# A change to a kernel

A Trainium2 kernel in Tile for eight cores. Each change is traced through the code before it is run; then its result is given, and at the end why.

## The inputs

From the reference program:

~~~python
kernel_name = 'mk_macaron_d1_jaxref_r4_27bbfe'
~~~

The reference program's inputs, by name, type and shape, before any split over the cores:

~~~text
L0_attn_hidden_states: bfloat16 [2, 1024, 512]
L0_attn_Wq: bfloat16 [512, 1024]
L0_attn_Wk: bfloat16 [512, 1024]
L0_attn_Wv: bfloat16 [512, 2048]
L0_attn_Wg: bfloat16 [512, 2048]
L0_attn_Ws: bfloat16 [512, 1024]
L0_attn_Wo: bfloat16 [2048, 512]
L0_attn_g_norm_weight: bfloat16 [128]
L0_ffn_w_router: bfloat16 [2, 512]
L0_ffn_w_fc: bfloat16 [2, 2048, 512]
L0_ffn_w_proj: bfloat16 [2, 512, 2048]
~~~

## The kernel

This version passes the check below.

~~~python
from concourse import mybir
import concourse.bass as bass
F32 = mybir.dt.float32
BF = mybir.dt.bfloat16
I32 = mybir.dt.int32
CAP = 160
AF = mybir.ActivationFunctionType
ALU = mybir.AluOpType
AX = mybir.AxisListType
CORES = ("core_a", "core_b", "hbm")
GROUPS = [list(range(8))]
def input_shard_spec():
    return {
        "L0_attn_hidden_states": ("core_a", None, None),
        "L0_attn_Wq": (None, CORES),
        "L0_attn_Wk": (None, CORES),
        "L0_attn_Wv": (None, CORES),
        "L0_attn_Wg": (None, CORES),
        "L0_attn_Ws": (None, CORES),
    }
def kernel(tc, ins, outs):
    nc = tc.nc
    PS = bass.MemoryType.PSUM
    x_d = ins["L0_attn_hidden_states"]
    out_d = outs[0]
    with (
        tc.sbuf_pool(name="const", bufs=1) as const,
        tc.sbuf_pool(name="wts", bufs=1) as wts,
        tc.sbuf_pool(name="acts", bufs=1) as acts,
        tc.sbuf_pool(name="small", bufs=3) as small,
    ):
        x_sb = acts.tile([128, 2, 512], BF, name="x_sb")
        me = nc.scalar.partition_id()
        x_v = x_d[0, :, :].rearrange("(t q p) d -> q p t d", t=2, q=4)
        nc.scalar.dma_start(out=x_sb[:], in_=x_v[bass.ds(me % 4, 1), :, :, :].rearrange("o p t d -> (o p) t d"))
        wr = const.tile([128, 2, 512], BF, name="wr")
        nc.scalar.dma_start(out=wr[:], in_=ins["L0_ffn_w_router"][:, :].flatten().unsqueeze(0).broadcast_to([128, 1024]).rearrange("p (e d) -> p e d", e=2))
        wfc = [wts.tile([128, 4, 2048], BF, name=f"wfc{e}") for e in range(2)]
        wpj = [wts.tile([128, 16, 512], BF, name=f"wpj{e}") for e in range(2)]
        for e, lo, n in ((0, 0, 512), (0, 512, 512), (0, 1024, 1024), (1, 0, 1024), (1, 1024, 1024)):
            nc.sync.dma_start_transpose(wfc[e][:, :, lo:lo + n], ins["L0_ffn_w_fc"][e, lo:lo + n, :])
        for e, dh, lo, n in ((0, 0, 0, 2048), (1, 0, 0, 2048), (0, 1, 0, 2048), (1, 1, 0, 1024), (1, 1, 1024, 1024)):
            nc.sync.dma_start_transpose(wpj[e][:, lo // 128:(lo + n) // 128, dh * 256:dh * 256 + 256], ins["L0_ffn_w_proj"][e, dh * 256:dh * 256 + 256, lo:lo + n])
        gw_b = const.tile([128, 1], BF, name="gw_b")
        nc.scalar.dma_start(out=gw_b[:], in_=ins["L0_attn_g_norm_weight"][:].unsqueeze(1))
        wA = wts.tile([128, 4, 896], BF, name="wA")
        for nm, lo, w in (("Ws", 512, 128), ("Wq", 768, 128), ("Wk", 640, 128), ("Wv", 0, 256), ("Wg", 256, 256)):
            nc.sync.dma_start(out=wA[:, :, lo:lo + w], in_=ins["L0_attn_" + nm][:, :].rearrange("(k p) c -> p k c", p=128))
        wo = wts.tile([128, 16, 512], BF, name="wo")
        nc.sync.dma_start(out=wo[:], in_=ins["L0_attn_Wo"][:, :].rearrange("(k p) c -> p k c", p=128))
        ident = const.tile([128, 128], BF, name="ident")
        ones = const.tile([128, 128], BF, name="ones")
        tri = const.tile([128, 128], BF, name="tri")
        zeros = const.tile([128, 512], BF, name="zeros")
        nc.gpsimd.memset(zeros[:], 0.0)
        mhalf = const.tile([128, 8], F32, name="mhalf")
        nc.vector.memset(ones[:], 1.0)
        nc.vector.memset(mhalf[:], -0.5)
        nc.gpsimd.affine_select(out=tri[:], in_=ones[:], pattern=[[1, 128]], compare_op=ALU.is_ge, fill=0.0, base=0, channel_multiplier=-1)
        nc.gpsimd.affine_select(out=ident[:], in_=tri[:], pattern=[[-1, 128]], compare_op=ALU.is_ge, fill=0.0, base=0, channel_multiplier=1)
        bds = [const.tile([128, 2, 2, 192], BF, name=f"bd{i}") for i in range(2)]
        for t_ in bds:
            nc.gpsimd.memset(t_[:], 0.0)
        mask4 = const.tile([128, 4, 128], BF, name="mask4")
        gw = const.tile([128, 1], F32, name="gw")
        wdiff = const.tile([128, 512], F32, name="wdiff")
        def late_constants():
            for i in range(4):
                nc.gpsimd.tensor_copy(mask4[:, i, :], tri[:])
            nc.gpsimd.tensor_scalar(out=gw[:], in0=gw_b[:], scalar1=0.5, scalar2=None, op0=ALU.mult)
        iota = const.tile([128, 256], BF, name="iota")
        itok = const.tile([128, 2, 2], F32, name="itok")
        wsum = const.tile([128, 1], F32, name="wsum")
        nc.gpsimd.iota(iota[:], pattern=[[1, 256]], base=0, channel_multiplier=0, allow_small_or_imprecise_dtypes=True)
        nc.gpsimd.iota(itok[:, :, 0], pattern=[[128, 2]], base=0, channel_multiplier=1, allow_small_or_imprecise_dtypes=True)
        nc.vector.tensor_scalar(out=itok[:, :, 1], in0=itok[:, :, 0], scalar1=-1.0, scalar2=-768.0, op0=ALU.mult, op1=ALU.add)
        late_constants()
        xnT = [acts.tile([128, 4, 128], BF, name=f"xnT{t}") for t in range(2)]
        mv = acts.tile([128, 2, 2], F32, name="mv")
        nb = acts.tile([128, 2], F32, name="nb")
        rs = acts.tile([128, 2], F32, name="rs")
        dl = acts.tile([128, 2], F32, name="dl")
        dc = acts.tile([128, 2], F32, name="dc")
        m1 = acts.tile([128, 2], BF, name="m1")
        xn = acts.tile([128, 2, 512], BF, name="xn")
        junk = acts.tile([128, 512], BF, name="junk")
        x1 = acts.tile([128, 2, 512], F32, name="x1")
        x2 = acts.tile([128, 2, 512], F32, name="x2")
        def rsqrt(out, in_, n):
            nc.gpsimd.tensor_tensor(out=out, in0=in_, in1=mhalf[:, 0:n], op=ALU.pow)
        def stats(src, t):
            st = small.tile([128, 6], F32, name="st")
            nc.vector.bn_stats(out=st[:], in_=src[:, t, :])
            nc.vector.bn_aggr(out=mv[:, t, :], in_=st[:])
            nc.vector.tensor_scalar(out=nb[:, t:t + 1], in0=mv[:, t, 1:2], scalar1=1e-5, scalar2=None, op0=ALU.add)
            rsqrt(rs[:, t:t + 1], nb[:, t:t + 1], 1)
        def layernorm_T(src, t, psum):
            stats(src, t)
            nc.vector.tensor_scalar(out=xn[:, t, :], in0=src[:, t, :], scalar1=mv[:, t, 0:1], scalar2=rs[:, t:t + 1], op0=ALU.subtract, op1=ALU.mult)
            tp = psum.tile([128, 4, 128], BF, name="tp")
            for k in range(4):
                nc.tensor.transpose(tp[:, k, :], xn[:, t, k * 128:(k + 1) * 128], ident[:])
            if t == 0:
                nc.scalar.copy(xnT[t][:], tp[:])
            else:
                nc.vector.tensor_copy(xnT[t][:], tp[:])
        def route(src, t):
            stats(src, t)
            nc.vector.tensor_tensor_reduce(out=junk[:], in0=src[:, t, :], in1=wdiff[:], scale=1.0, scalar=0.0, op0=ALU.mult, op1=ALU.add, accum_out=dl[:, t:t + 1])
            nc.vector.scalar_tensor_tensor(out=dc[:, t:t + 1], in0=mv[:, t, 0:1], scalar=wsum[:], in1=dl[:, t:t + 1], op0=ALU.mult, op1=ALU.subtract)
            nc.vector.tensor_scalar(out=m1[:, t:t + 1], in0=dc[:, t:t + 1], scalar1=0.0, scalar2=None, op0=ALU.is_lt)
            nc.vector.scalar_tensor_tensor(out=nb[:, t:t + 1], in0=mv[:, t, 0:1], scalar=-1.0, in1=rs[:, t:t + 1], op0=ALU.mult, op1=ALU.mult)
            nc.scalar.activation(xn[:, t, :], src[:, t, :], AF.Identity, scale=rs[:, t:t + 1], bias=nb[:, t:t + 1])
        def ffn(src, dst, done):
            with (
                tc.psum_pool(name="ffn_acc", bufs=1) as pacc,
                tc.sbuf_pool(name="ffn_sb", bufs=2) as fsb,
                tc.sbuf_pool(name="ffn_one", bufs=1) as f1,
            ):
                yT = [pacc.tile([128, 2, 256], F32, name=f"yT{h}") for h in range(2)]
                P = f1.tile([128, 2, 256], BF, name="P")
                PT = f1.tile([128, 2, 256], BF, name="PT")
                pos = f1.tile([128, 2, 3], F32, name="pos")
                cf = f1.tile([128, 2], F32, name="cf")
                over = f1.tile([128, 1], I32, name="over")
                xs = [f1.tile([128, 4, CAP], BF, name=f"xs{e}") for e in range(2)]
                los = (0, 256 - CAP)
                t1 = f1.tile([128, 2], F32, name="t1")
                t2 = f1.tile([128, 1], F32, name="t2")
                def gather_cols(pool, sel, e, lo, n, dstT, act):
                    for t in range(2):
                        nc.vector.tensor_scalar(out=sel[:, t, 0:n], in0=iota[:, lo:lo + n], scalar1=pos[:, t, e:e + 1], scalar2=None, op0=ALU.is_equal)
                    xp = pool.tile([128, 4, 256], F32, name="hp")
                    for k in range(4):
                        for t in range(2):
                            nc.tensor.matmul(xp[:, k, 0:n], xn[:, t, k * 128:(k + 1) * 128], sel[:, t, 0:n], start=(t == 0), stop=(t == 1))
                    if act:
                        nc.scalar.copy(dstT[:, :, 0:n], xp[:, :, 0:n])
                    else:
                        nc.vector.tensor_copy(dstT[:, :, 0:n], xp[:, :, 0:n])
                def up(pool, sb, xs, e, s, n, a):
                    hp = pool.tile([128, 4, 256], F32, name="hp")
                    for m in range(4):
                        for k in range(4):
                            nc.tensor.matmul(hp[:, m, 0:n], wfc[e][:, k, bass.ds(s * 512 + m * 128, 128)], xs[:, k, 0:n], start=(k == 0), stop=(k == 3))
                    hl = sb.tile([128, 4, n], BF, name="hl")
                    h2 = sb.tile([128, 4, n], BF, name="h2")
                    for q in range(2):
                        o = slice(2 * q, 2 * q + 2)
                        nc.scalar.activation(hl[:, o, :], hp[:, o, 0:n], AF.Relu)
                        nc.vector.tensor_add(h2[:, o, :], hp[:, o, 0:n], hl[:, o, :])
                        nc.vector.tensor_mul(a[:, o, :], h2[:, o, :], h2[:, o, :])
                def down(a, e, s, lo, n, half, last=False):
                    for m in range(4):
                        for k in range(2):
                            d = half * 256 + k * 128
                            nc.tensor.matmul(yT[half][:, k, lo:lo + n], wpj[e][:, bass.ds(s * 4 + m, 1), d:d + 128].rearrange("p o d -> p (o d)"), a[:, m, :], start=False, stop=(last and m == 3), skip_group_check=True)
                with (
                    tc.psum_pool(name="ffn_h", bufs=2) as ph,
                    tc.psum_pool(name="ffn_tp", bufs=1) as ptp,
                ):
                    for h in range(2):
                        nc.tensor.matmul(yT[h][:].rearrange("p k s -> p (k s)"), zeros[:, 0:128], zeros[:], start=True, stop=False, skip_group_check=True)
                    cp = ptp.tile([128, 4], F32, name="cp")
                    nc.tensor.matmul(cp[:, 2:3], ones[:], m1[:, 0:1], start=True, stop=False)
                    nc.tensor.matmul(cp[:, 2:3], ones[:], m1[:, 1:2], start=False, stop=True)
                    nc.tensor.matmul(cp[:, 0:1], tri[:], m1[:, 0:1], start=True, stop=True)
                    nc.tensor.matmul(cp[:, 1:2], tri[:], m1[:, 1:2], start=True, stop=False)
                    nc.tensor.matmul(cp[:, 1:2], ones[:], m1[:, 0:1], start=False, stop=True)
                    nc.vector.tensor_scalar(out=t2[:], in0=cp[:, 2:3], scalar1=-128.0, scalar2=None, op0=ALU.add)
                    nc.vector.tensor_mul(t2[:], t2[:], t2[:])
                    nc.vector.tensor_scalar(out=over[:], in0=t2[:], scalar1=float((CAP - 128) ** 2) + 0.5, scalar2=None, op0=ALU.is_gt)
                    nc.vector.tensor_sub(pos[:, :, 2], itok[:, :, 0], cp[:, 0:2])
                    nc.vector.scalar_tensor_tensor(out=pos[:, :, 0], in0=m1[:], scalar=1024.0, in1=pos[:, :, 2], op0=ALU.mult, op1=ALU.add)
                    nc.vector.tensor_mul(t1[:], m1[:], itok[:, :, 1])
                    nc.vector.scalar_tensor_tensor(out=pos[:, :, 1], in0=t1[:], scalar=1024.0, in1=pos[:, :, 2], op0=ALU.add, op1=ALU.add)
                    for e in range(2):
                        sel = fsb.tile([128, 2, CAP], BF, name="sel")
                        gather_cols(ph, sel, e, los[e], CAP, xs[e], e == 0)
                    nc.vector.tensor_tensor(out=pos[:, :, 2], in0=pos[:, :, 0], in1=pos[:, :, 1], op=ALU.min)
                    for t in range(2):
                        nc.vector.tensor_scalar(out=P[:, t, :], in0=iota[:], scalar1=pos[:, t, 2:3], scalar2=None, op0=ALU.is_equal)
                    pt = ptp.tile([128, 2, 256], BF, name="pt")
                    for j in range(2):
                        for t in range(2):
                            nc.tensor.transpose(pt[:, j, t * 128:(t + 1) * 128], P[:, t, j * 128:(j + 1) * 128], ident[:])
                    nc.vector.tensor_copy(PT[:], pt[:])
                    ab = small.tile([128, 2], F32, name="ab")
                    en = small.tile([128, 2], F32, name="en")
                    nc.vector.scalar_tensor_tensor(out=ab[:], in0=dc[:], scalar=-1.0, in1=dc[:], op0=ALU.mult, op1=ALU.min)
                    nc.vector.tensor_mul(ab[:], ab[:], rs[:])
                    nc.scalar.activation(en[:], ab[:], AF.Exp)
                    nc.vector.tensor_scalar(out=cf[:], in0=en[:], scalar1=1.0, scalar2=8.0, op0=ALU.add, op1=ALU.mult)
                    nc.vector.reciprocal(cf[:], cf[:])
                    ov = nc.values_load(over[0:1, 0:1], min_val=0, max_val=1, skip_runtime_bounds_check_because="a comparison gives 0 or 1")
                with tc.If(ov > 0):
                    REST = 256 - CAP
                    with (
                        tc.psum_pool(name="ffr_h", bufs=2) as phr,
                        tc.sbuf_pool(name="ffr_sb", bufs=2) as rsb,
                        tc.sbuf_pool(name="ffr_one", bufs=1) as r1,
                    ):
                        xr = r1.tile([128, 4, REST], BF, name="xr")
                        for e, lo in ((0, CAP), (1, 0)):
                            selr = rsb.tile([128, 2, REST], BF, name="selr")
                            gather_cols(phr, selr, e, lo, REST, xr, True)
                            with tc.For_i(0, 4) as s:
                                ar = rsb.tile([128, 4, REST], BF, name="ar")
                                up(phr, rsb, xr, e, s, REST, ar)
                                for h in range(2):
                                    down(ar, e, s, lo, REST, h)
                a_all = f1.tile([128, 2, 16, CAP], BF, name="a_all")
                with tc.manual_schedule(engines={mybir.EngineType.PE}):
                    with tc.psum_pool(name="ffn_h2", bufs=2) as ph:
                        for e in range(2):
                            for s in range(4):
                                up(ph, fsb, xs[e], e, s, CAP, a_all[:, e, 4 * s:4 * s + 4, :])
                    with tc.psum_pool(name="ffn_y", bufs=1) as py:
                        ysT = [f1.tile([128, 2, 256], BF, name=f"ysT{h}") for h in range(2)]
                        ys = [f1.tile([128, 2, 256], BF, name=f"ys{h}") for h in range(2)]
                        for h in range(2):
                            for e in range(2):
                                for s in range(4):
                                    down(a_all[:, e, 4 * s:4 * s + 4, :], e, s, los[e], CAP, h, e == 1 and s == 3)
                        for h in range(2):
                            for k in range(2):
                                (nc.scalar.copy if k == 0 else nc.vector.tensor_copy)(ysT[h][:, k, :], yT[h][:, k, :])
                            yp = py.tile([128, 2, 256], BF, name=f"yp{h}")
                            for k in range(2):
                                for j in range(2):
                                    nc.tensor.transpose(yp[:, j, k * 128:(k + 1) * 128], ysT[h][:, k, j * 128:(j + 1) * 128], ident[:])
                            nc.scalar.copy(ys[h][:], yp[:])
                            yo = py.tile([128, 2, 256], F32, name=f"yo{h}")
                            for t in range(2):
                                for j in range(2):
                                    nc.tensor.matmul(yo[:, t, :], PT[:, j, t * 128:(t + 1) * 128], ys[h][:, j, :], start=(j == 0), stop=(j == 1))
                                nc.vector.scalar_tensor_tensor(out=dst(t, h), in0=yo[:, t, :], scalar=cf[:, t:t + 1], in1=src[:, t, h * 256:h * 256 + 256], op0=ALU.mult, op1=ALU.add)
                            done(h, py)
        def attention(att, xg, oT, a2a, wo_tile):
            hs = [slice(0, 64), slice(64, 128)]
            E = att.tile([128, 8, 2, 128], BF, name="E")
            ET = att.tile([128, 8, 2, 128], BF, name="ET")
            rz = att.tile([128, 8, 256], F32, name="rz")
            rzb = att.tile([128, 8, 256], BF, name="rzb")
            def xtile(c, b, k):
                return xg[c // 4][:, b * 4 + c % 4, k, :]
            def xpair(c2, b, k):
                r = b * 4 + (c2 % 2) * 2
                return xg[c2 // 2][:, r:r + 2, k, :]
            with (
                tc.psum_pool(name="pp", bufs=2) as pp,
                tc.psum_pool(name="pset", bufs=2) as pset,
                tc.psum_pool(name="pa", bufs=1) as pa,
                tc.sbuf_pool(name="w2", bufs=2) as w2,
                tc.sbuf_pool(name="pr", bufs=2) as pr,
                tc.sbuf_pool(name="s4", bufs=4) as s4,
            ):
                P, S = {}, {}
                ecum = [att.tile([128, 256], F32, name=f"ecum{i}") for i in range(2)]
                zs = {}
                def front_s(c2):
                    sp = pp.tile([128, 2, 2, 128], F32, name="ps")
                    for c in (2 * c2, 2 * c2 + 1):
                        for b in range(2):
                            for k in range(4):
                                nc.tensor.matmul(sp[:, c % 2, b, :], xtile(c, b, k), wA[:, k, 512:640], start=(k == 0), stop=(k == 3))
                    sc_ = w2.tile([128, 512], F32, name="sc_")
                    nc.vector.tensor_scalar(out=sc_[:], in0=sp[:].rearrange("p c b f -> p (c b f)"), scalar1=32.0, scalar2=-32.0, op0=ALU.min, op1=ALU.max)
                    nc.scalar.activation(E[:, 2 * c2:2 * c2 + 2, :, :].rearrange("p c b f -> p (c b f)"), sc_[:], AF.Exp)
                def front_z(c2):
                    if c2 % 2 == 0:
                        zs[c2 // 2] = pset.tile([128, 2, 512], F32, name="set")
                    zp = zs[c2 // 2][:, c2 % 2, :].rearrange("p (c f) -> p c f", c=2)
                    tp = pa.tile([128, 2, 2, 128], BF, name="ov")
                    for c in (2 * c2, 2 * c2 + 1):
                        Ec = E[:, c, :, :].rearrange("p b f -> p (b f)")
                        nc.tensor.matmul(zp[:, c % 2, :], tri[:], Ec, start=True, stop=(c == 0))
                        if c > 0:
                            Ep = E[:, c - 1, :, :].rearrange("p b f -> p (b f)")
                            if c == 1:
                                nc.vector.tensor_copy(ecum[1][:], Ep)
                                eb_ap = Ep
                            else:
                                eb = w2.tile([128, 256], BF, name="eb")
                                nc.vector.tensor_add(ecum[c % 2][:], ecum[(c - 1) % 2][:], Ep)
                                nc.vector.tensor_copy(eb[:], ecum[c % 2][:])
                                eb_ap = eb[:]
                            nc.tensor.matmul(zp[:, c % 2, :], ones[:], eb_ap, start=False, stop=True)
                        for b in range(2):
                            nc.tensor.transpose(tp[:, c % 2, b, :], E[:, c, b, :], ident[:])
                    nc.vector.tensor_copy(ET[:, 2 * c2:2 * c2 + 2, :, :], tp[:])
                def inverses():
                    for g in range(2):
                        nc.scalar.activation(rz[:, 4 * g:4 * g + 4, :].rearrange("p c f -> p (c f)"), zs[g][:].rearrange("p c f -> p (c f)"), AF.Ln)
                    for g in range(2):
                        nc.scalar.activation(rz[:, 4 * g:4 * g + 4, :], rz[:, 4 * g:4 * g + 4, :], AF.Exp, scale=-1.0)
                        nc.gpsimd.tensor_copy(rzb[:, 4 * g:4 * g + 4, :], rz[:, 4 * g:4 * g + 4, :])
                stp = pa.tile([128, 512], F32, name="stp")[:, 0:384].rearrange("p (b f) -> p b f", b=2)
                mask_h = mask4[:].rearrange("p (h b) t -> p h (b t)", h=2)
                def proj_qk(c2, early=False):
                    qT = pr.tile([128, 2, 2, 128], BF, name="qT")
                    kT = pr.tile([128, 2, 2, 128], BF, name="kT")
                    for dst, lo, sc in ((qT, 768, 0.125), (kT, 640, 1.0)):
                        ps = pp.tile([128, 2, 256], F32, name="ps")
                        for b in range(2):
                            for k in range(4):
                                nc.tensor.matmul(ps[:, b, :], wA[:, k, lo:lo + 128], xpair(c2, b, k), start=(k == 0), stop=(k == 3))
                        o_ap, i_ap = dst[:].rearrange("p c b t -> p b c t"), ps[:].rearrange("p b (c t) -> p b c t", c=2)
                        if early:
                            nc.vector.tensor_scalar(out=o_ap, in0=i_ap, scalar1=sc, scalar2=None, op0=ALU.mult)
                        else:
                            nc.scalar.activation(o_ap, i_ap, AF.Copy, scale=sc)
                    P[c2] = (qT, kT)
                def proj_kv(ci, early=False):
                    qT, kT = P[ci // 2]
                    c = ci % 2
                    K = s4.tile([128, 2, 128], BF, name="K")
                    V = s4.tile([128, 2, 256], BF, name="V")
                    tk = pp.tile([128, 2, 128], BF, name="ps")
                    for b in range(2):
                        nc.tensor.transpose(tk[:, b, :], kT[:, c, b, :], ident[:])
                    nc.vector.tensor_copy(K[:], tk[:])
                    ps = pp.tile([128, 2, 256], F32, name="ps")
                    for b in range(2):
                        for k in range(4):
                            nc.tensor.matmul(ps[:, b, :], xtile(ci, b, k), wA[:, k, 0:256], start=(k == 0), stop=(k == 3))
                    if early:
                        nc.vector.tensor_copy(V[:], ps[:])
                    else:
                        nc.scalar.copy(V[:], ps[:])
                    S[ci] = dict(K=K, V=V, q=qT[:, c, :, :], k=kT[:, c, :, :])
                def proj_g(ci):
                    G = s4.tile([128, 2, 256], BF, name="G")
                    ps = pp.tile([128, 2, 256], F32, name="ps")
                    for b in range(2):
                        for k in range(4):
                            nc.tensor.matmul(ps[:, b, :], xtile(ci, b, k), wA[:, k, 256:512], start=(k == 0), stop=(k == 3))
                    th = w2.tile([128, 2, 256], BF, name="th")
                    nc.scalar.activation(th[:], ps[:], AF.Tanh, scale=0.5)
                    nc.vector.scalar_tensor_tensor(out=G[:], in0=th[:], scalar=1.0, in1=ps[:], op0=ALU.add, op1=ALU.mult)
                    S[ci]["G"] = G
                def stage_a(ci):
                    d = S[ci]
                    qc, kc = d["q"], d["k"]
                    if ci > 0:
                        sts = d["sts"] = bds[ci % 2]
                        nc.scalar.copy(sts[0:64, :, 0, :], stp[0:64, :, :])
                        nc.scalar.copy(sts[64:128, :, 1, :], stp[64:128, :, :])
                    ps = d["ps"] = pset.tile([128, 2, 512], F32, name="set")
                    for b in range(2):
                        for h in range(2):
                            nc.tensor.matmul(ps[:, h, b * 128:b * 128 + 128], kc[hs[h], b, :], qc[hs[h], b, :], start=True, stop=True)
                    a1s = w2.tile([128, 4, 128], BF, name="a1s")
                    nc.vector.tensor_mul(a1s[:].rearrange("p (h b) t -> p h (b t)", h=2), ps[:, :, 0:256], mask_h)
                    if ci < 7:
                        for b in range(2):
                            for h in range(2):
                                nc.tensor.matmul(stp[hs[h], b, 0:64], d["K"][:, b, hs[h]], E[:, ci, b, hs[h]], start=(ci == 0 and b == 0), stop=True, skip_group_check=True)
                                nc.tensor.matmul(stp[hs[h], b, 64:192], E[:, ci, b, hs[h]], d["V"][:, b, h * 128:(h + 1) * 128], start=False, stop=True, skip_group_check=True)
                    okp = ps[:, 0, 256:512]
                    for b in range(2):
                        if ci > 0:
                            nc.tensor.matmul(okp[:, b * 128:b * 128 + 128], qc[:, b, :], sts[:, b, :, 0:64], start=True, stop=False, skip_group_check=True)
                        for h in range(2):
                            nc.tensor.matmul(okp[:, b * 128 + h * 64:b * 128 + h * 64 + 64], a1s[:, 2 * h + b, :], E[:, ci, b, hs[h]], start=(ci == 0), stop=True, skip_group_check=True)
                    ok = w2.tile([128, 4, 64], F32, name="ok")
                    nc.vector.tensor_mul(ok[:].rearrange("p i m -> p (i m)"), okp, rz[:, ci, :])
                    mx = s4.tile([128, 4], F32, name="mx")
                    nc.vector.tensor_reduce(out=mx[:], in_=ok[:], axis=AX.X, op=ALU.max)
                    nc.vector.tensor_tensor(out=ok[:], in0=ok[:], in1=mx[:].unsqueeze(2).broadcast_to([128, 4, 64]), op=ALU.subtract)
                    ex = d["ex"] = w2.tile([128, 4, 64], BF, name="ex")
                    nc.scalar.activation(ex[:], ok[:], AF.Exp)
                def stage_b(ci):
                    d = S[ci]
                    ps, ex = d["ps"], d["ex"]
                    u = w2.tile([128, 2, 128], BF, name="u")
                    nc.vector.tensor_mul(u[:].rearrange("p b f -> p (b f)"), ex[:].rearrange("p i m -> p (i m)"), rzb[:, ci, :])
                    tu = ps[:, 1, 256:384].bitcast(BF)
                    for b in range(2):
                        nc.tensor.transpose(tu[:, b * 128:b * 128 + 128], u[:, b, :], ident[:])
                    uT = w2.tile([128, 2, 128], BF, name="uT")
                    nc.vector.tensor_copy(uT[:].rearrange("p b t -> p (b t)"), tu)
                    sm = s4.tile([128, 4], F32, name="sm")
                    nc.vector.reduce_sum(out=sm[:], in_=ex[:], axis=AX.X)
                    for b in range(2):
                        for h in range(2):
                            nc.tensor.matmul(ps[:, h, b * 128:b * 128 + 128], ET[hs[h], ci, b, :], uT[hs[h], b, :], start=True, stop=True)
                    a2s = w2.tile([128, 4, 128], BF, name="a2s")
                    nc.vector.tensor_mul(a2s[:].rearrange("p (h b) t -> p h (b t)", h=2), ps[:, :, 0:256], mask_h)
                    ov = pa.tile([128, 4, 128], F32, name="ov")
                    for b in range(2):
                        if ci > 0:
                            nc.tensor.matmul(ov[:, 2 * b:2 * b + 2, :], uT[:, b, :], d["sts"][:, b, :, 64:192], start=True, stop=False, skip_group_check=True)
                        for h in range(2):
                            nc.tensor.matmul(ov[:, 2 * b + h, :], a2s[:, 2 * h + b, :], d["V"][:, b, h * 128:(h + 1) * 128], start=(ci == 0), stop=True, skip_group_check=True)
                    og = s4.tile([128, 4, 128], BF, name="og")
                    nc.vector.tensor_mul(og[:].rearrange("p i v -> p (i v)"), ov[:].rearrange("p i v -> p (i v)"), d["G"][:].rearrange("p b f -> p (b f)"))
                    ms = s4.tile([128, 4], F32, name="ms")
                    sq = w2.tile([128, 128], BF, name="sq")
                    for i in range(4):
                        nc.scalar.activation(sq[:], ov[:, i, :], AF.Square, accum_out=ms[:, i:i + 1])
                    s2 = s4.tile([128, 4], F32, name="s2")
                    nc.vector.scalar_tensor_tensor(out=s2[:], in0=sm[:], scalar=1e-5, in1=sm[:], op0=ALU.mult, op1=ALU.mult)
                    nc.vector.scalar_tensor_tensor(out=s2[:], in0=ms[:], scalar=1.0 / 128, in1=s2[:], op0=ALU.mult, op1=ALU.add)
                    f = s4.tile([128, 4], F32, name="f")
                    rsqrt(f[:], s2[:], 4)
                    d["og"], d["f"] = og, f
                def stage_c(ci):
                    dg = w2.tile([128, 4, 128], BF, name="dg")
                    to = pp.tile([128, 2, 2, 128], F32, name="ps")
                    for i in range(4):
                        nc.vector.tensor_scalar(out=dg[:, i, :], in0=ident[:], scalar1=S[ci]["f"][:, i:i + 1], scalar2=None, op0=ALU.mult)
                        nc.tensor.matmul(to[:, i // 2, i % 2, :], S[ci]["og"][:, i, :], dg[:, i, :], start=True, stop=True)
                    nc.scalar.activation(oT[ci // 4][:].rearrange("p (b s) h t -> p b s h t", b=2)[:, :, ci % 4, :, :], to[:], AF.Copy, scale=gw[:])
                with tc.manual_schedule(engines={mybir.EngineType.Activation}):
                    front_s(0)
                    front_s(1)
                    front_z(0)
                    front_s(2)
                    front_z(1)
                    front_s(3)
                    front_z(2)
                    front_z(3)
                    inverses()
                    proj_qk(0, True)
                    proj_kv(0, True)
                    proj_kv(1, True)
                    proj_qk(1, True)
                    proj_g(0)
                    proj_g(1)
                for i in range(10):
                    if i < 8:
                        stage_a(i)
                    if 0 <= i - 1 < 8:
                        stage_b(i - 1)
                    if i + 2 < 8:
                        if i % 2 == 0 and i > 0:
                            proj_qk((i + 2) // 2)
                        proj_kv(i + 2)
                        proj_g(i + 2)
                    if i - 2 >= 0:
                        stage_c(i - 2)
                    if i == 5:
                        a2a(0)
                a2a(1)
                wo_tile(0, pa, "stp")
        def body(cc):
            nc.vector.tensor_sub(wdiff[:], wr[:, 1, :], wr[:, 0, :])
            nc.vector.reduce_sum(out=wsum[:], in_=wdiff[:], axis=AX.X)
            for t in range(2):
                route(x_sb, t)
            def send_x(h, psum):
                if h == 0:
                    return
                for t in range(2):
                    layernorm_T(x1, t, psum)
                    inc = cc.remote_dma_broadcast_einops(xg[t][:].rearrange("p r k t -> p r (k t)"), xnT[t][:].rearrange("p k t -> p (k t)"), remote_sem=cc.sems[t], repeat="R p f -> S p R f")
                    cc.wait_inc(cc.sems[t], inc, acquire=[xg[t][:]])
            ffn(x_sb, lambda t, h: x1[:, t, h * 256:h * 256 + 256], send_x)
            def a2a(t):
                inc = cc.remote_dma_broadcast_einops(oR[t][:].rearrange("p r h t -> p r (h t)"), oT[t][:].rearrange("p s h t -> p s (h t)"), remote_sem=cc.sems[2 + t], rearrange="R p S f -> S p R f")
                cc.wait_inc(cc.sems[2 + t], inc, acquire=[oR[t][:]])
            def wo_tile(t, psum, name):
                po = psum.tile([128, 512], F32, name=name)
                for f in range(16):
                    nc.tensor.matmul(po[:], oR[t][:, f // 2, f % 2, :], wo[:, f, :], start=(f == 0), stop=(f == 15))
                nc.vector.tensor_add(x2[:, t, :], x1[:, t, :], po[:])
                route(x2, t)
            with tc.sbuf_pool(name="att", bufs=1) as att:
                attention(att, xg, oT, a2a, wo_tile)
            with tc.psum_pool(name="pwo", bufs=1) as pwo:
                wo_tile(1, pwo, "po")
            def send_y(h, psum):
                inc = cc.remote_dma_broadcast_einops(xg[h][:].rearrange("p r k t -> p r (k t)"), y[h][:].rearrange("p t d -> p (t d)"), remote_sem=cc.sems[4 + h], repeat="R p f -> S p R f")
                cc.wait_inc(cc.sems[4 + h], inc, acquire=[xg[h][:]])
            ffn(x2, lambda t, h: y[h][:, t, :], send_y)
        xg = [acts.tile([128, 8, 4, 128], BF, name=f"xg{t}") for t in range(2)]
        oT = [acts.tile([128, 8, 2, 128], BF, name=f"oT{t}") for t in range(2)]
        oR = [acts.tile([128, 8, 2, 128], BF, name=f"oR{t}") for t in range(2)]
        y = [acts.tile([128, 2, 256], BF, name=f"y{h}") for h in range(2)]
        with tc.collective(replica_groups=GROUPS, shared_outs=[xg[0][:], xg[1][:], oR[0][:], oR[1][:]], sems=6) as cc:
            body(cc)
        o_v = out_d[:, :, :].rearrange("b (t q p) (h d) -> h b t p q d", t=2, q=4, h=2)
        for h in range(2):
            every = xg[h][:].rearrange("p r k t -> p r (k t)").rearrange("p r (t d) -> p r t d", t=2)
            for b in range(2):
                for t in range(2):
                    nc.sync.dma_start(out=o_v[h, b, t], in_=every[:, 4 * b:4 * b + 4, t, :])
~~~

## The check

Each version is built for the chip and then run in the instruction-level simulator with its race detector on. The run must end, and the outputs must be finite and agree with the reference within bounds. A version can fail by a data race, a semaphore race, a deadlock, NaN or inf, wrong values, a read of memory that it has not written, or a refusal by the build. The simulator fills memory that was never written with NaN and refuses most reads of bytes that still belong to an earlier tile. Tile gives a tile its slot at its first write; tiles of one tag take their slots in the order in which the code first writes them, while other ready work may be reordered; a deadlock over slots is found when the kernel is built.

## Change 1, to the kernel above

~~~diff
--- before.py
+++ after.py
@@ -29,12 +29,12 @@
         tc.sbuf_pool(name="acts", bufs=1) as acts,
         tc.sbuf_pool(name="small", bufs=3) as small,
     ):
+        wr = const.tile([128, 2, 512], BF, name="wr")
+        nc.scalar.dma_start(out=wr[:], in_=ins["L0_ffn_w_router"][:, :].flatten().unsqueeze(0).broadcast_to([128, 1024]).rearrange("p (e d) -> p e d", e=2))
         x_sb = acts.tile([128, 2, 512], BF, name="x_sb")
         me = nc.scalar.partition_id()
         x_v = x_d[0, :, :].rearrange("(t q p) d -> q p t d", t=2, q=4)
         nc.scalar.dma_start(out=x_sb[:], in_=x_v[bass.ds(me % 4, 1), :, :, :].rearrange("o p t d -> (o p) t d"))
-        wr = const.tile([128, 2, 512], BF, name="wr")
-        nc.scalar.dma_start(out=wr[:], in_=ins["L0_ffn_w_router"][:, :].flatten().unsqueeze(0).broadcast_to([128, 1024]).rearrange("p (e d) -> p e d", e=2))
         wfc = [wts.tile([128, 4, 2048], BF, name=f"wfc{e}") for e in range(2)]
         wpj = [wts.tile([128, 16, 512], BF, name=f"wpj{e}") for e in range(2)]
         for e, lo, n in ((0, 0, 512), (0, 512, 512), (0, 1024, 1024), (1, 0, 1024), (1, 1024, 1024)):
@@ -88,28 +88,28 @@
         x2 = acts.tile([128, 2, 512], F32, name="x2")
         def rsqrt(out, in_, n):
             nc.gpsimd.tensor_tensor(out=out, in0=in_, in1=mhalf[:, 0:n], op=ALU.pow)
-        def stats(src, t):
-            st = small.tile([128, 6], F32, name="st")
-            nc.vector.bn_stats(out=st[:], in_=src[:, t, :])
-            nc.vector.bn_aggr(out=mv[:, t, :], in_=st[:])
-            nc.vector.tensor_scalar(out=nb[:, t:t + 1], in0=mv[:, t, 1:2], scalar1=1e-5, scalar2=None, op0=ALU.add)
-            rsqrt(rs[:, t:t + 1], nb[:, t:t + 1], 1)
-        def layernorm_T(src, t, psum):
-            stats(src, t)
+        def stats(src, t, st=None):
+            if st is None:
+                st = small.tile([128, 6], F32, name="st")[:]
+                nc.vector.bn_stats(out=st, in_=src[:, t, :])
+            nc.vector.bn_aggr(out=mv[:, t, :], in_=st)
+            nc.gpsimd.tensor_scalar(out=rs[:, t:t + 1], in0=mv[:, t, 1:2], scalar1=1e-5, scalar2=-0.5, op0=ALU.add, op1=ALU.pow)
+            nc.gpsimd.scalar_tensor_tensor(out=nb[:, t:t + 1], in0=mv[:, t, 0:1], scalar=-1.0, in1=rs[:, t:t + 1], op0=ALU.mult, op1=ALU.mult)
+        def layernorm_T(src, t, psum, st):
+            stats(src, t, st)
             nc.vector.tensor_scalar(out=xn[:, t, :], in0=src[:, t, :], scalar1=mv[:, t, 0:1], scalar2=rs[:, t:t + 1], op0=ALU.subtract, op1=ALU.mult)
-            tp = psum.tile([128, 4, 128], BF, name="tp")
+            tp = psum[:].rearrange("p j (k t) -> p (j k) t", k=2)
             for k in range(4):
                 nc.tensor.transpose(tp[:, k, :], xn[:, t, k * 128:(k + 1) * 128], ident[:])
             if t == 0:
-                nc.scalar.copy(xnT[t][:], tp[:])
+                nc.scalar.copy(xnT[t][:], tp)
             else:
-                nc.vector.tensor_copy(xnT[t][:], tp[:])
+                nc.vector.tensor_copy(xnT[t][:], tp)
         def route(src, t):
             stats(src, t)
             nc.vector.tensor_tensor_reduce(out=junk[:], in0=src[:, t, :], in1=wdiff[:], scale=1.0, scalar=0.0, op0=ALU.mult, op1=ALU.add, accum_out=dl[:, t:t + 1])
             nc.vector.scalar_tensor_tensor(out=dc[:, t:t + 1], in0=mv[:, t, 0:1], scalar=wsum[:], in1=dl[:, t:t + 1], op0=ALU.mult, op1=ALU.subtract)
             nc.vector.tensor_scalar(out=m1[:, t:t + 1], in0=dc[:, t:t + 1], scalar1=0.0, scalar2=None, op0=ALU.is_lt)
-            nc.vector.scalar_tensor_tensor(out=nb[:, t:t + 1], in0=mv[:, t, 0:1], scalar=-1.0, in1=rs[:, t:t + 1], op0=ALU.mult, op1=ALU.mult)
             nc.scalar.activation(xn[:, t, :], src[:, t, :], AF.Identity, scale=rs[:, t:t + 1], bias=nb[:, t:t + 1])
         def ffn(src, dst, done):
             with (
@@ -211,31 +211,39 @@
                                     down(ar, e, s, lo, REST, h)
                 a_all = f1.tile([128, 2, 16, CAP], BF, name="a_all")
                 with tc.manual_schedule(engines={mybir.EngineType.PE}):
-                    with tc.psum_pool(name="ffn_h2", bufs=2) as ph:
+                    with tc.psum_pool(name="ffn_h2", bufs=3) as ph:
                         for e in range(2):
                             for s in range(4):
                                 up(ph, fsb, xs[e], e, s, CAP, a_all[:, e, 4 * s:4 * s + 4, :])
                     with tc.psum_pool(name="ffn_y", bufs=1) as py:
                         ysT = [f1.tile([128, 2, 256], BF, name=f"ysT{h}") for h in range(2)]
                         ys = [f1.tile([128, 2, 256], BF, name=f"ys{h}") for h in range(2)]
-                        for h in range(2):
-                            for e in range(2):
-                                for s in range(4):
-                                    down(a_all[:, e, 4 * s:4 * s + 4, :], e, s, los[e], CAP, h, e == 1 and s == 3)
-                        for h in range(2):
-                            for k in range(2):
-                                (nc.scalar.copy if k == 0 else nc.vector.tensor_copy)(ysT[h][:, k, :], yT[h][:, k, :])
-                            yp = py.tile([128, 2, 256], BF, name=f"yp{h}")
+                        yp = [py.tile([128, 2, 256], BF, name=f"yp{h}") for h in range(2)]
+                        def accumulate(h, es):
+                            for e, s in es:
+                                down(a_all[:, e, 4 * s:4 * s + 4, :], e, s, los[e], CAP, h, e == 1 and s == 3)
+                        def to_slots(h):
+                            nc.scalar.copy(ysT[h][:], yT[h][:])
                             for k in range(2):
                                 for j in range(2):
-                                    nc.tensor.transpose(yp[:, j, k * 128:(k + 1) * 128], ysT[h][:, k, j * 128:(j + 1) * 128], ident[:])
-                            nc.scalar.copy(ys[h][:], yp[:])
-                            yo = py.tile([128, 2, 256], F32, name=f"yo{h}")
+                                    nc.tensor.transpose(yp[h][:, j, k * 128:(k + 1) * 128], ysT[h][:, k, j * 128:(j + 1) * 128], ident[:])
+                            nc.scalar.copy(ys[h][:], yp[h][:])
+                        def unsort(h):
                             for t in range(2):
+                                yo = py.tile([128, 256], F32, name=f"yo{h}{t}")
                                 for j in range(2):
-                                    nc.tensor.matmul(yo[:, t, :], PT[:, j, t * 128:(t + 1) * 128], ys[h][:, j, :], start=(j == 0), stop=(j == 1))
-                                nc.vector.scalar_tensor_tensor(out=dst(t, h), in0=yo[:, t, :], scalar=cf[:, t:t + 1], in1=src[:, t, h * 256:h * 256 + 256], op0=ALU.mult, op1=ALU.add)
-                            done(h, py)
+                                    nc.tensor.matmul(yo[:], PT[:, j, t * 128:(t + 1) * 128], ys[h][:, j, :], start=(j == 0), stop=(j == 1))
+                                nc.vector.scalar_tensor_tensor(out=dst(t, h), in0=yo[:], scalar=cf[:, t:t + 1], in1=src[:, t, h * 256:h * 256 + 256], op0=ALU.mult, op1=ALU.add)
+                            done(h, yp)
+                        blocks = [(e, s) for e in range(2) for s in range(4)]
+                        accumulate(0, blocks)
+                        accumulate(1, blocks[:2])
+                        to_slots(0)
+                        accumulate(1, blocks[2:4])
+                        unsort(0)
+                        accumulate(1, blocks[4:])
+                        to_slots(1)
+                        unsort(1)
         def attention(att, xg, oT, a2a, wo_tile):
             hs = [slice(0, 64), slice(64, 128)]
             E = att.tile([128, 8, 2, 128], BF, name="E")
@@ -446,14 +454,17 @@
                 wo_tile(0, pa, "stp")
         def body(cc):
             nc.vector.tensor_sub(wdiff[:], wr[:, 1, :], wr[:, 0, :])
-            nc.vector.reduce_sum(out=wsum[:], in_=wdiff[:], axis=AX.X)
+            nc.scalar.activation(xn[:, 0, :], wdiff[:], AF.Copy, accum_out=wsum[:])
             for t in range(2):
                 route(x_sb, t)
-            def send_x(h, psum):
+            sts = [const.tile([128, 2, 6], F32, name=f"sts{t}") for t in range(2)]
+            def send_x(h, yp):
+                for t in range(2):
+                    nc.vector.bn_stats(out=sts[t][:, h, :], in_=x1[:, t, h * 256:h * 256 + 256])
                 if h == 0:
                     return
                 for t in range(2):
-                    layernorm_T(x1, t, psum)
+                    layernorm_T(x1, t, yp[t], sts[t][:])
                     inc = cc.remote_dma_broadcast_einops(xg[t][:].rearrange("p r k t -> p r (k t)"), xnT[t][:].rearrange("p k t -> p (k t)"), remote_sem=cc.sems[t], repeat="R p f -> S p R f")
                     cc.wait_inc(cc.sems[t], inc, acquire=[xg[t][:]])
             ffn(x_sb, lambda t, h: x1[:, t, h * 256:h * 256 + 256], send_x)
@@ -470,7 +481,7 @@
                 attention(att, xg, oT, a2a, wo_tile)
             with tc.psum_pool(name="pwo", bufs=1) as pwo:
                 wo_tile(1, pwo, "po")
-            def send_y(h, psum):
+            def send_y(h, yp):
                 inc = cc.remote_dma_broadcast_einops(xg[h][:].rearrange("p r k t -> p r (k t)"), y[h][:].rearrange("p t d -> p (t d)"), remote_sem=cc.sems[4 + h], repeat="R p f -> S p R f")
                 cc.wait_inc(cc.sems[4 + h], inc, acquire=[xg[h][:]])
             ffn(x2, lambda t, h: y[h][:, t, :], send_y)
~~~

### Trace

1. Hunks in order.
 - Load order: the `wr` DMA now precedes the `x_sb` DMA, both on `nc.scalar`.
 - `stats`: optional `st`; `rs` from one `nc.gpsimd.tensor_scalar` (add, pow); `nb` from `nc.gpsimd.scalar_tensor_tensor`.
 - `layernorm_T`: takes a PSUM tile and ready statistics; `tp` becomes a view of that tile.
 - `route`: the vector write of `nb` is gone.
 - `ffn`: `ffn_h2` has `bufs=3`; `yp` made up front; `yo{h}{t}` has four tags; down blocks of half 1 are interleaved with `to_slots(0)` and `unsort(0)`; `done` receives `yp`.
 - `body`: `wsum` from a ScalarE Copy with `accum_out`; new `sts[t]` tiles; `send_x` collects half statistics; `send_y` renames a parameter.

2. Load order. `wr` and `x_sb` are distinct tiles with distinct sources, and `me` is still computed before the `ds(me % 4, 1)` that uses it. The first readers are `tensor_sub(wdiff...)` and `route`, whose waits Tile derives from the tile accesses. Nothing depends on which load is issued first.

3. PSUM banks, with 2 KiB per bank and eight banks. `yT0` and `yT1` are 2*256*4 = 2048 bytes each: two banks.
 - Start of `ffn`: `hp` is 4*256*4 = 4096 bytes, two banks, times two slots = 4; `cp` and `pt` take one each; 2+4+2 = 8. Both pools close before the `If`.
 - `ffn_h2`: three slots of two banks = 6; 2+6 = 8. Exactly full.
 - `ffn_y`: `yp0`, `yp1` (1 KiB, padded to a bank) and `yo00`, `yo01`, `yo10`, `yo11`: six banks; 2+6 = 8. It opens after `ffn_h2` closes.
 All three moments fit, with nothing to spare.

4. Three `hp` slots by hand. Block (0,0) takes slot 0, (0,1) slot 1, (0,2) slot 2; block (0,3) needs the Relu and `tensor_add` reads of (0,0), and (1,3), the eighth, takes slot 1 after (1,0). None of those reads needs a later PE instruction, so the fixed PE order cannot form a cycle. `hl` and `h2` still have two slots each, and their consumers are on VectorE ahead of the next writes.

5. The interleaved accumulation. Does a group in `yT[1]` get cleared by work for half 0? Each `yT[h]` was opened by one `start=True` zero matmul over its full bank, and `down` uses `start=False`. The transposes go to `yp[0]` and the `start=(j == 0)` matmuls to `yo00`/`yo01`, in other banks. The Trainium skill page on PSUM says that the clear covers only the bank holding the output, by quadrants, so `yT[1]` keeps its bits. Coverage: half 0 runs eight blocks; half 1 runs 2, then 2, then 4, eight in all, with (1,3) last in each. No block is lost or doubled.

6. Collisions. `nc.scalar.copy(ysT[0][:], yT[0][:])` reads bank `yT0` while PE may be writing `yT1`; these are separate tiles in separate banks. The later transposes into `yp[0]` wait on `ysT[0]`, and `ys[0]` on those transposes. PE order: half 0, two blocks, transposes 0, two blocks, unsort 0, four blocks, transposes 1, unsort 1. Each wait in that list points to earlier PE work through ScalarE or VectorE, so it ends.

7. Reuse of `yp` by `layernorm_T`. `"p j (k t) -> p (j k) t", k=2` turns [128,2,256] into [128,4,128]; j steps 256 and k steps 128, so they merge. The bytes of `yp[0]` were last read by `scalar.copy(ys[0]...)`, those of `yp[1]` by the copy to `ys[1]`. `done(1, yp)` is called after both in program order, and the same tile objects carry the write-after-read dependency. Each of the 128-column BF transposes is even and contiguous, and `xnT[t]` then reads all four. The pool is still open at the call.

8. Statistics by halves. `done(0, yp)` follows the two `scalar_tensor_tensor` writes of `x1[:, t, 0:256]`, and writes `sts[t][:, 0, :]` for t = 0, 1. `done(1, yp)` writes `sts[t][:, 1, :]` from columns 256:512, then `bn_aggr` reads the full [128,2,6]. Could it read an unwritten group? Both groups are written before the first `layernorm_T`. The counts are 256 and 256, so the combined mean and variance are those of 512. The tiles hold 48 bytes of data per partition each in `const`, a negligible growth.

9. `rs` and `nb`. The old chain was (var + 1e-5) then power -0.5 on GpSimd; the new instruction does both, same value. Inputs and outputs are SBUF F32 tiles, so the GpSimd ban on PSUM is not touched. `nb` = -mean*rs is written right after `rs` by the same engine on the same partitions; the cores each own their partitions, so the cross-core staleness does not apply, and Tile tracks the read after write. `route` reads `nb` on ScalarE later. In `layernorm_T`, `nb` is written but unused; `rs` is overwritten only after the earlier reader `tensor_mul(ab[:], ab[:], rs[:])`, by dependency. The add and mult forms appear elsewhere; whether a scalar pow and the scalar_tensor_tensor form are accepted on GpSimd the Trainium skill does not say. Pow itself already ran on that engine through `tensor_tensor`. That leaves a small build risk.

10. `wsum`. `nc.scalar.activation(xn[:, 0, :], wdiff[:], AF.Copy, accum_out=wsum[:])` has an F32 accumulator. The skill's ScalarE tables page says that fp32 results are summed along the free dimension, so BF rounding affects only the discarded `xn`. `wsum` is [128,1], first written here, read in `route`. `xn[:, 0, :]` is overwritten by `route(x_sb, 0)` on ScalarE, a tracked write after write, before `gather_cols` reads it. `xn[:, 1, :]` is written by `route(x_sb, 1)`.

11. Remote traffic. `send_y(0)` can go out while half 1 still accumulates. Might a peer still read `xg[0]` for attention? The sender's `y` needs `x2`, which needs `oR[0]` and `oR[1]` from every peer; a peer's `oT` for its last chunks follows its reads of `xg` through `proj_g` and `proj_kv`. So the arrival is after those reads. Semaphores 4 and 5 each have one send and one wait; 0 and 1 likewise keep send then wait per t. The send precedes its own wait on every core.

12. Weighing. Banks total eight at each phase, the split accumulation keeps its bits, and statistics are fully written. The riskiest new access is the transpose into `yp[t]` inside `layernorm_T`, closed by `nc.scalar.copy(ys[h][:], yp[h][:])` preceding `done(h, yp)` on the same tile. The remaining doubt is operand acceptance of the two GpSimd instructions. The forecast is a pass.

Verdict before the run: it passes the check (chance of passing: 82 in 100).

### Result

The version was refused by the build.

~~~text
AssertionError: tensor_scalar on nc.gpsimd: op0=add and op1=pow must each be one of bypass, add, subtract, mult, max, min, is_equal, is_gt, is_ge, is_le, is_lt, the Pool engine's TENSOR_SCALAR op set (neuron-cc: NCC_IXCG966 "Instruction engine check failed (Pool)"; a bit-vector op pair is a Vector-engine-only form there, NCC_IBIR766). not_equal and the bit-vector ops run on nc.vector.tensor_scalar; divide, pow, mod and abs_max on neither engine's tensor_scalar
~~~

## Trying a fix

The message refuses a `tensor_scalar` on `nc.gpsimd` with `op0=add` and `op1=pow`: `pow` is not in the Pool engine's printed set. The only such pair is the `rs` line that change 1 put into `stats`, where `scalar2=-0.5` replaced the add into `nb` followed by `rsqrt`. Step 9 left this form as a doubt, since `pow` had run there only through `tensor_tensor`. The repair must supply the same power without that pair. `pow` is on neither engine's `tensor_scalar`, so moving the line to VectorE does not help. The add can stay on GpSimd, and the existing `rsqrt` helper supplies the power from `mhalf`. The other GpSimd `tensor_scalar`, for `gw`, uses only `mult`; no second printed place has the slip.

~~~diff
--- before.py
+++ after.py
@@ -94,5 +94,6 @@
                 nc.vector.bn_stats(out=st, in_=src[:, t, :])
             nc.vector.bn_aggr(out=mv[:, t, :], in_=st)
-            nc.gpsimd.tensor_scalar(out=rs[:, t:t + 1], in0=mv[:, t, 1:2], scalar1=1e-5, scalar2=-0.5, op0=ALU.add, op1=ALU.pow)
+            nc.gpsimd.tensor_scalar(out=nb[:, t:t + 1], in0=mv[:, t, 1:2], scalar1=1e-5, scalar2=None, op0=ALU.add)
+            rsqrt(rs[:, t:t + 1], nb[:, t:t + 1], 1)
             nc.gpsimd.scalar_tensor_tensor(out=nb[:, t:t + 1], in0=mv[:, t, 0:1], scalar=-1.0, in1=rs[:, t:t + 1], op0=ALU.mult, op1=ALU.mult)
         def layernorm_T(src, t, psum, st):
~~~

The add alone is in the printed set, and `rsqrt` is the form the passing kernel used. `nb` holds the sum until `rsqrt` has read it, then takes -mean*rs on the same engine and partitions, with the dependency tracked. No tile or bank is added. The remaining risk is that the first refusal hid another: `scalar_tensor_tensor` on GpSimd comes right after it and has not been built yet. Its `mult` operations favour acceptance, but the form is unproven. Chance of passing: 66 in 100.

The patched version was refused by the build.

~~~text
ValueError: I-194: Engine Pool is invalid for TensorScalarPtr instruction. Must be DVE. A scalar_tensor_tensor runs only on the Vector engine (DVE), and the compiler refuses the program. Use nc.vector.scalar_tensor_tensor
~~~

### A second try, on top of the first

The first fault is gone: the new message no longer names `pow`. The first patch fell short only in leaving the next line, whose own refusal the first message had hidden. The message says that a `scalar_tensor_tensor` runs only on the Vector engine and refuses Pool. In the code the sole such call on GpSimd is the `nb` line that change 1 wrote at the end of `stats`; `route` had computed the same -mean*rs on `nc.vector` before. Every other printed `scalar_tensor_tensor` is already on `nc.vector`. The repair can supply that product on an engine that takes the form. Naming VectorE in place keeps `nb` inside `stats`, as the change wanted.

~~~diff
--- before.py
+++ after.py
@@ -96,5 +96,5 @@
             nc.gpsimd.tensor_scalar(out=nb[:, t:t + 1], in0=mv[:, t, 1:2], scalar1=1e-5, scalar2=None, op0=ALU.add)
             rsqrt(rs[:, t:t + 1], nb[:, t:t + 1], 1)
-            nc.gpsimd.scalar_tensor_tensor(out=nb[:, t:t + 1], in0=mv[:, t, 0:1], scalar=-1.0, in1=rs[:, t:t + 1], op0=ALU.mult, op1=ALU.mult)
+            nc.vector.scalar_tensor_tensor(out=nb[:, t:t + 1], in0=mv[:, t, 0:1], scalar=-1.0, in1=rs[:, t:t + 1], op0=ALU.mult, op1=ALU.mult)
         def layernorm_T(src, t, psum, st):
             stats(src, t, st)
~~~

The line is now the operation that `route` ran in the passing kernel, with the same operands and engine. Tile makes it wait for `rsqrt`, which reads the old `nb` and writes `rs`, and makes the ScalarE activation wait for it. No space is added and no other GpSimd form is new. What remains is anything that the two refusals hid, chiefly `bn_aggr` over the two-group `sts` tiles and the full PSUM, whose banks count to eight. Chance of passing: 83 in 100.

The patched version passed the check.

The run confirms that the build accepts the three patched lines and that the outputs agree; it was not on a chip. The patch cures the fault for the check and adds no order beyond the data's own. It gives up the fused power and `nb` on GpSimd. `nb` could also return to `route`, as `layernorm_T` never reads it. The first forecast's "Its `mult` operations favour acceptance" was wrong: the instruction form decided. The other hunks were not tested alone.

## Why change 1 failed

Acceptance is judged per instruction and engine, and the rule comes from the build's messages. An op allowed in one instruction on GpSimd is not thereby allowed in another. Before the change the add was a vector `tensor_scalar`, and `rsqrt` took the power through a GpSimd `tensor_tensor` with the exponent in the tile `mhalf`, which the build accepts.

The second refusal has a rule of its own: `scalar_tensor_tensor` is tied to VectorE as an instruction, whatever its ops are. What protected that product before was its place in `route` on `nc.vector`.

On a chip. The build refuses this version, so no program exists and nothing reaches a chip.

The trace in hindsight. Step 9 went wrong. It reached the deciding instructions and wrote: "Pow itself already ran on that engine through `tensor_tensor`. That leaves a small build risk." Acceptance of an op under one instruction was carried over to another. Its "the new instruction does both, same value" is false as well, since the build refuses that instruction. The kernel went through a constant tile `mhalf` just to give `tensor_tensor` its exponent, a detour that hinted at a limit on the scalar form.

The same step said that "The add and mult forms appear elsewhere". In the kernel before the change, GpSimd `tensor_scalar` is printed only with `mult`, in the `gw` line, and every `scalar_tensor_tensor` is on `nc.vector`. The step named both forms as doubts, and both were refused. Step 12 kept the doubt but ranked the transpose into `yp[t]` as the riskiest access.

Step 11 spoke of "its own wait", but by default `cc.wait_inc` holds no engine; later uses of the acquired buffers wait. The bank sums in step 3 hold, and the patched version passed with them unchanged.

To carry over. When a change moves arithmetic to another engine or fuses it into one instruction, check first that the engine takes the instruction at all, then each op against the set that this instruction accepts there; an op that ran through `tensor_tensor` shows nothing about `tensor_scalar` or `scalar_tensor_tensor`.
